# A change to a kernel

A Trainium2 kernel in Tile for eight cores. Each change is traced through the code before it is run; then its result is given, and at the end why.

## The inputs

From the reference program:

~~~python
kernel_name = 'mk_adj_preln_d2_adj_256_b15b07'
~~~

The reference program's inputs, by name, type and shape, before any split over the cores:

~~~text
x: bfloat16 [64, 256, 256]
adj: bfloat16 [64, 256, 256]
L0_gnn_w_se: bfloat16 [3, 256]
L0_gnn_b_se: bfloat16 [3]
L0_gnn_conv1_w: bfloat16 [256, 256, 1]
L0_gnn_bn1_g: bfloat16 [256]
L0_gnn_bn1_b: bfloat16 [256]
L0_gnn_bn1_m: bfloat16 [256]
L0_gnn_bn1_v: bfloat16 [256]
L0_gnn_conv2_w: bfloat16 [256, 256, 17]
L0_gnn_bn2_g: bfloat16 [256]
L0_gnn_bn2_b: bfloat16 [256]
L0_gnn_bn2_m: bfloat16 [256]
L0_gnn_bn2_v: bfloat16 [256]
L0_gnn_w_msg: bfloat16 [256, 256]
L0_gnn_b_msg: bfloat16 [256]
L0_gnn_w_ih: bfloat16 [768, 512]
L0_gnn_b_ih: bfloat16 [768]
L0_gnn_w_hh: bfloat16 [768, 256]
L0_gnn_b_hh: bfloat16 [768]
L1_gnn_weight: bfloat16 [512, 256]
L1_gnn_bias: bfloat16 [256]
~~~

## The kernel

This version passes the check below.

~~~python
import contextlib
from concourse import mybir, bass
from concourse.libnrt import PhysicalAddress, get_dma_mask_from_physical, logical_to_physical_core_id
AF = mybir.ActivationFunctionType
ALU = mybir.AluOpType
BF = mybir.dt.bfloat16
F32 = mybir.dt.float32
EPS = 1e-5
ARMS = 512
GROUPS = [list(range(8))]
O_W2, O_SL, O_IH, O_HH, O_US, O_X, O_D, O_E, O_UG, O_XC = 0, 4352, 0, 6144, 9472, 16640, 25344, 36224, 46016, 103360
def input_shard_spec():
    sh = ("core_a", "core_b", "hbm")
    return {"x": (sh, None, None), "adj": (sh, None, None), "L0_gnn_conv2_w": ("core_a", "hbm", None)}
def send_to_rank0(tc, cc, sem, dst, src):
    for arm in tc.SwitchCoreId([mybir.EngineType.Pool], n=ARMS):
        rank = arm.logical % 8
        to = logical_to_physical_core_id(arm.logical - rank, arm.node_id_4)
        pa = PhysicalAddress.from_phys(to, node_id=arm.node_id_4)
        cc.remote_dma(dst[:, rank], src, remote_sem=sem, pid=pa.pnc, routing_id=pa.rid,
                      dma_engine_mask=get_dma_mask_from_physical(arm.pa.phys, to))
        if rank == 0:
            peers = [logical_to_physical_core_id(arm.logical + r, arm.node_id_4) for r in range(8)]
            total = sum(bin(get_dma_mask_from_physical(p, to)).count("1") for p in peers)
            cc.wait_inc(sem, total, acquire=[dst])
class Stream:
    def __init__(self, gen, t0, t1, work, after=(), lag=0.0):
        self.gen, self.t0, self.t1, self.work = gen, t0, t1, work
        self.after, self.lag = after, lag
        self.spent = self.ready = 0.0
        self.end = None
    def due(self):
        return self.t0 + (self.t1 - self.t0) * self.spent / self.work
    def start(self):
        if any(a.end is None for a in self.after):
            return None
        return max([self.ready] + [a.end + self.lag for a in self.after])
def schedule(streams):
    now = 0.0
    live = list(streams)
    while live:
        starts = [(st.start(), st) for st in live]
        starts = [(t, st) for t, st in starts if t is not None]
        now = max(now, min(t for t, _ in starts))
        st = min((x for t, x in starts if t <= now), key=lambda x: x.due())
        try:
            cost, delay = next(st.gen)
            now += cost
            st.spent += cost
            st.ready = now + delay
        except StopIteration:
            st.end = max(st.ready, 0.0)
            live.remove(st)
def chain(*gs):
    for g in gs:
        yield from g
def drain(g):
    for _ in g:
        pass
def kernel(tc, ins, outs):
    nc = tc.nc
    x, adj, out = ins["x"], ins["adj"], outs[0]
    NS = 8
    NP = NS // 2
    U = 34
    L = 8 * U
    sub, add, mult = ALU.subtract, ALU.add, ALU.mult
    PE = mybir.EngineType.PE
    with contextlib.ExitStack() as stack:
        cst = stack.enter_context(tc.sbuf_pool(name="cst", bufs=1))
        wk = stack.enter_context(tc.sbuf_pool(name="wk", bufs=2))
        ps = stack.enter_context(tc.psum_pool(name="ps", bufs=1))
        ov = stack.enter_context(tc.sbuf_pool(name="ov", bufs=1))
        def mmt(name="mm"):
            return ps.tile([128, 512], F32, name=name, tag="mm", bufs=6)
        def tpt(name="tp"):
            return ps.tile([128, 1024], BF, name=name, tag="tp", bufs=2)
        idn = cst.tile([128, 128], BF, name="idn")
        mhalf = cst.tile([128, 4], F32, name="mhalf")
        x_sb = cst.tile([128, 16, 256], BF, name="x_sb")
        xr = x[:, :, :].rearrange("b (t p) d -> p (b t) d", p=128)
        ar = adj[:, :, :].rearrange("b (t p) d -> p (b t) d", p=128)
        w2 = ov.tile([128, 128, 17], BF, name="w2", offset=O_W2)
        vec = cst.tile([128, 32], BF, name="vec")
        vrow = {}
        for nm in ("bn1_v", "bn2_v", "bn1_g", "bn2_g", "bn1_m", "bn2_m", "bn1_b", "bn2_b", "b_ih", "b_hh"):
            vrow[nm] = 2 * len(vrow) if nm != "b_hh" else 22
        row = 28
        def vload(eng, nm):
            src = ins["L0_gnn_" + nm]
            n = src.shape[0] // 128
            eng.dma_start(out=vec[:, vrow[nm]:vrow[nm] + n], in_=src[:].rearrange("(r p) -> p r", p=128))
        w1 = cst.tile([128, 2, 256], BF, name="w1")
        wse = cst.tile([128, 256], BF, name="wse")
        bse = cst.tile([128, 3], BF, name="bse")
        wm = cst.tile([128, 2, 256], BF, name="wm")
        adj_sb = ov.tile([128, NP, 4, 256], BF, name="adj_sb", offset=O_XC)
        bmb = cst.tile([128, 256], BF, name="bmb")
        brow = cst.tile([128, 256], BF, name="brow")
        wih = ov.tile([128, 6, 512], BF, name="wih", offset=O_IH)
        whh = ov.tile([128, 6, 256], BF, name="whh", offset=O_HH)
        wl1 = cst.tile([128, 4, 256], BF, name="wl1")
        SLR = [ov.tile([128, 1280], BF, name="SLR%d" % h, offset=(O_SL, O_XC + 4096)[h]) for h in range(2)]
        SL = [t[:, 0:1024].rearrange("p (s t m) -> p s t m", s=4, t=2) for t in SLR]
        SR = [t[:, 1024:1280].rearrange("p (t s c) -> p t s c", t=2, s=4) for t in SLR]
        def xload(eng, a, b):
            eng.dma_start(out=x_sb[:, a:b, :], in_=xr[:, a:b, :])
        xload(nc.sync, 0, 4)
        vload(nc.scalar, "bn2_v")
        vload(nc.sync, "bn1_v")
        vload(nc.scalar, "bn2_g")
        xload(nc.sync, 4, 8)
        nc.scalar.dma_start(out=w1[:], in_=ins["L0_gnn_conv1_w"][:, :, :].rearrange("(t p) i k -> p t (i k)", p=128))
        nc.sync.dma_start(out=w2[:], in_=ins["L0_gnn_conv2_w"][:, :, :])
        vload(nc.scalar, "bn1_g")
        xload(nc.sync, 8, 16)
        for p in range(0, NP, 2):
            nc.sync.dma_start(out=adj_sb[:, p:p + 2].rearrange("p a t d -> p (a t) d"), in_=ar[:, 4 * p:4 * p + 8, :])
        nc.gpsimd.memset(idn[:], 0.0)
        nc.gpsimd.affine_select(out=idn[:], in_=idn[:], compare_op=ALU.not_equal, fill=1.0, base=0,
                                pattern=[[-1, 128]], channel_multiplier=1)
        nc.gpsimd.memset(mhalf[:], -0.5)
        nc.gpsimd.memset(wse[:], 0.0)
        nc.vector.memset(brow[:], 0.0)
        vload(nc.scalar, "b_ih")
        vload(nc.scalar, "b_hh")
        nc.scalar.dma_start(out=wse[0:3, :], in_=ins["L0_gnn_w_se"][:, :])
        for nm in ("bn1_m", "bn1_b", "bn2_m", "bn2_b"):
            vload(nc.gpsimd, nm)
        nc.scalar.dma_start(out=bse[:], in_=ins["L0_gnn_b_se"][:].unsqueeze(0).to_broadcast([128, 3]))
        nc.sync.dma_start(out=wm[:], in_=ins["L0_gnn_w_msg"][:, :].rearrange("(t p) i -> p t i", p=128))
        nc.sync.dma_start(out=bmb[:], in_=ins["L0_gnn_b_msg"][:].unsqueeze(0).to_broadcast([128, 256]))
        nc.sync.dma_start(out=brow[0:1, :], in_=ins["L1_gnn_bias"][:].unsqueeze(0))
        nc.vector.memset(SLR[0][:], 0.0)
        def late_loads():
            yield
            nc.sync.dma_start(out=wih[:], in_=ins["L0_gnn_w_ih"][:, :].rearrange("(t p) i -> p t i", p=128))
            nc.sync.dma_start(out=whh[:], in_=ins["L0_gnn_w_hh"][:, :].rearrange("(t p) i -> p t i", p=128))
            nc.sync.dma_start(out=wl1[:], in_=ins["L1_gnn_weight"][:, :].rearrange("(t p) i -> p t i", p=128))
        X = [ov.tile([128, 2, 4, L], BF, name="X%d" % h, offset=O_X + 4352 * h) for h in range(2)]
        D = ov.tile([128, 2, 10, L], BF, name="D", offset=O_D)
        E = ov.tile([128, 2, 9, L], BF, name="E", offset=O_E)
        e0 = cst.tile([128, 128], BF, name="e0")
        def diag(h):
            v = SLR[h][:, 0:1152].rearrange("p (s x) -> p s x", x=288)
            return v[:, :, 0:256].rearrange("p s (t m) -> p s t m", t=2)
        def ones(h):
            nc.gpsimd.memset(diag(h)[:, :, :, 9:11], 1.0)
            nc.gpsimd.memset(SR[h][:, :, :, 11:13], 1.0)
        def fills():
            for h in range(2):
                xv = X[h][:].rearrange("p e q (r u) -> p (e q r) u", u=U)
                nc.gpsimd.memset(xv[:, :, 0:1], 0.0)
                nc.gpsimd.memset(xv[:, :, U - 1:U], 0.0)
                if h == 0:
                    ones(0)
                yield
            nc.gpsimd.memset(e0[:], 0.0)
            nc.gpsimd.memset(e0[0:1, :], 1.0)
            yield
        P1 = tc.manual_schedule(engines={PE, mybir.EngineType.SP, mybir.EngineType.DVE, mybir.EngineType.Pool, mybir.EngineType.Activation})
        P1.__enter__()
        bnv = cst.tile([128, 4], F32, name="bnv")
        sc = cst.tile([128, 4], F32, name="sc")
        bi = cst.tile([128, 4], F32, name="bi")
        sco = cst.tile([128, 1], F32, name="sco")
        vT = cst.tile([128, 32], F32, name="vT")
        brz = cst.tile([128, 4], F32, name="brz")
        bih, bhh = vrow["b_ih"], vrow["b_hh"]
        pid = nc.vector.partition_id()
        spid = nc.sync.snap(nc.sync.partition_id())
        g8 = nc.vector.snap((pid % 4 // 2) * 8)
        ot = nc.vector.snap(pid // 4)
        def vectors():
            nc.vector.tensor_scalar(bnv[:], vec[:, 0:4], EPS, None, op0=add)
            nc.gpsimd.tensor_tensor(bnv[:], bnv[:], mhalf[:], op=ALU.pow)
            yield
            nc.vector.tensor_tensor(sc[:], bnv[:], vec[:, 4:8], op=mult)
            nc.vector.tensor_copy(sco[:], sc[:, bass.ds(ot + 2, 1)])
            yield
            nc.vector.tensor_tensor(bi[:], sc[:], vec[:, 8:12], op=mult)
            nc.vector.tensor_tensor(bi[:], vec[:, 12:16], bi[:], op=sub)
            yield
            nc.vector.tensor_copy(vT[:, bih:28], vec[:, bih:28])
            nc.vector.tensor_tensor(brz[:], vec[:, bih:bih + 4], vec[:, bhh:bhh + 4], op=add)
            yield
        US = ov.tile([128, 28, 128], BF, name="US", offset=O_US)
        CUT = (0, 3, 9, 19, 28)
        UG = [ov.tile([128, 8, 128 * (b - a)], BF, name="UG%d" % q, offset=O_UG + 2048 * a) for q, (a, b) in enumerate(zip(CUT, CUT[1:]))]
        SLOT = (16, 19, 22, 25, 9, 3, 6, 12, 0, 15)
        def cweights():
            w2c = wk.tile([128, 128, 8], BF, name="w2c", tag="gT")
            w2t = wk.tile([128, 128], BF, name="w2t", tag="pb")
            nc.vector.tensor_scalar(w2c[:], w2[:, :, bass.ds(g8, 8)], sco[:, 0:1], None, op0=mult)
            nc.vector.tensor_scalar(w2t[:], w2[:, :, 16], sco[:, 0:1], None, op0=mult)
            yield
            tp = tpt()
            for k in range(8):
                nc.tensor.transpose(tp[:, k * 128:(k + 1) * 128], w2c[:, :, k], idn[:])
            nc.scalar.activation(US[:, 16:28].rearrange("p (k x) o -> p x k o", x=3)[:, 0:2],
                                 tp[:].rearrange("p (x k o) -> p x k o", x=2, k=4), AF.Copy)
            tp = tpt()
            nc.tensor.transpose(tp[:, 0:128], w2t[:], idn[:])
            yield
            c6 = US[:, 16:28].rearrange("p (a x) o -> p a x o", x=6)
            c3 = US[:, 0:15].rearrange("p (a x) o -> p a x o", x=3)
            ctx = tc.collective(replica_groups=GROUPS, shared_outs=[u[:] for u in UG], sems=4, alternate_barrier_sems=True)
            cc = ctx.__enter__()
            def send(q):
                a, b = CUT[q], CUT[q + 1]
                cc.remote_dma_broadcast_einops(UG[q][:], US[:, a:b].rearrange("p k o -> p (k o)"),
                                               remote_sem=cc.sems[q], repeat="R p f -> S p R f")
            nc.vector.tensor_tensor(c3[:, 1:3, 0:2], US[:, 16:22].rearrange("p (a x) o -> p a x o", x=3)[:, :, 0:2],
                                    US[:, 22:28].rearrange("p (a x) o -> p a x o", x=3)[:, :, 0:2], op=add)
            nc.vector.tensor_tensor(US[:, 0:2], US[:, 3:5], US[:, 6:8], op=add)
            nc.vector.tensor_tensor(c3[:, 0:3, 2], c3[:, 0:3, 0], c3[:, 0:3, 1], op=add)
            send(0)
            yield
            send(1)
            nc.vector.tensor_copy(US[:, 15], tp[:, 0:128])
            nc.vector.tensor_tensor(c3[:, 3:5, 0:2], c6[:, :, 0:2], c6[:, :, 3:5], op=add)
            nc.vector.tensor_tensor(c3[:, 3:5, 2], c3[:, 3:5, 0], c3[:, 3:5, 1], op=add)
            t3 = US[:, 16:28].rearrange("p (a x) o -> p a x o", x=3)
            nc.vector.tensor_tensor(t3[:, :, 2], t3[:, :, 0], t3[:, :, 1], op=add)
            send(2)
            send(3)
            for q in range(4):
                cc.wait_inc(cc.sems[q], 16, acquire=[UG[q][:]])
            ctx.__exit__(None, None, None)
            yield
        def wmat(m, x, v, i, o):
            sl = SLOT[m] + x
            q = max(j for j in range(4) if CUT[j] <= sl)
            c = (sl - CUT[q]) * 128
            return UG[q][:, 4 * o + 2 * v + i, c:c + 128]
        def copy(eng, o, i):
            if eng is nc.scalar:
                nc.scalar.activation(o, i, AF.Copy)
            else:
                nc.vector.tensor_copy(o, i)
        def wtrans(dst, src, nk, no, engs):
            for k0 in range(nk):
                tp = tpt()
                for o in range(no):
                    nc.tensor.transpose(tp[:, o * 128:(o + 1) * 128], src[:, o, k0 * 128:(k0 + 1) * 128], idn[:])
                copy(engs[k0 % len(engs)], dst[:, k0, :], tp[:, 0:no * 128])
                yield 0.066 * no, 0.2
        w1T = cst.tile([128, 2, 256], BF, name="w1T")
        wmT = cst.tile([128, 2, 256], BF, name="wmT")
        wsT = cst.tile([128, 2, 4], BF, name="wsT")
        wihT = cst.tile([128, 4, 768], BF, name="wihT")
        whhT = cst.tile([128, 2, 768], BF, name="whhT")
        def ln_stats(src, t0, nt):
            g = ln_steps(src, t0, nt)
            next(g)
            return next(g)
        def ln_steps(src, t0, nt):
            st = wk.tile([128, 4, 6], F32, name="st")
            mv = wk.tile([128, 4, 2], F32, name="mv")
            rs = wk.tile([128, 4], F32, name="rs")
            for t in range(nt // 2):
                nc.vector.bn_stats(st[:, t, :], src[:, t0 + t, :])
            yield
            for t in range(nt // 2, nt):
                nc.vector.bn_stats(st[:, t, :], src[:, t0 + t, :])
            for t in range(nt):
                nc.vector.bn_aggr(mv[:, t, :], st[:, t, :])
            nc.vector.tensor_scalar(rs[:, 0:nt], mv[:, 0:nt, 1], EPS, None, op0=add)
            nc.gpsimd.tensor_tensor(rs[:, 0:nt], rs[:, 0:nt], mhalf[:, 0:nt], op=ALU.pow)
            yield mv, rs
        def ln_apply(src, dst, t0, nt, mv, rs, pool_tiles=(), act_tiles=()):
            if pool_tiles or act_tiles:
                nm = wk.tile([128, 4], F32, name="nm")
                nc.vector.scalar_tensor_tensor(nm[:, 0:nt], mv[:, 0:nt, 0], -1.0, rs[:, 0:nt], op0=mult, op1=mult)
            for t in range(nt):
                if t in pool_tiles:
                    nc.gpsimd.tensor_scalar(dst[:, t, :], src[:, t0 + t, :], rs[:, t:t + 1], nm[:, t:t + 1],
                                            op0=mult, op1=add)
                elif t in act_tiles:
                    nc.scalar.activation(dst[:, t, :], src[:, t0 + t, :], AF.Identity, scale=rs[:, t:t + 1], bias=nm[:, t:t + 1])
                else:
                    nc.vector.tensor_scalar(dst[:, t, :], src[:, t0 + t, :], mv[:, t, 0:1], rs[:, t:t + 1], op0=sub, op1=mult)
        hT = [cst.tile([128, 2, 1024], BF, name="hT%d" % h) for h in range(2)]
        def head(p):
            lg = ln_steps(x_sb, 4 * p, 4)
            next(lg)
            if p == 1:
                yield
            mv, rs = next(lg)
            yield
            xn = wk.tile([128, 4, 256], BF, name="xn", tag="f32")
            ln_apply(x_sb, xn, 4 * p, 4, mv, rs, pool_tiles=(3,), act_tiles=(2,))
            yield
            tp = tpt()
            for i in range(2):
                for t in range(4):
                    nc.tensor.transpose(tp[:, i * 512 + t * 128:i * 512 + (t + 1) * 128], xn[:, t, i * 128:(i + 1) * 128], idn[:])
            if p == 1:
                nc.vector.tensor_scalar(hT[p // 2][:, :, (p % 2) * 512:(p % 2 + 1) * 512], tp[:].rearrange("p (i n) -> p i n", i=2), 0.0, None, op0=ALU.max)
            else:
                nc.scalar.activation(hT[p // 2][:, :, (p % 2) * 512:(p % 2 + 1) * 512], tp[:].rearrange("p (i n) -> p i n", i=2), AF.Relu)
            yield 0.5, 1.3
            for o in range(2):
                acc = mmt()
                for k in range(2):
                    nc.tensor.matmul(acc[:], w1T[:, k, o * 128:(o + 1) * 128], hT[p // 2][:, k, (p % 2) * 512:(p % 2 + 1) * 512],
                                     start=(k == 0), stop=(k == 1))
                s0 = 2 * (p % 2)
                nc.scalar.activation(X[p // 2][:].rearrange("p e q (i s u) -> p (e q) i s u", i=2, s=4)[:, :, o, s0:s0 + 2, 1:33],
                                     acc[:].rearrange("p (s u r) -> p r s u", s=2, r=8), AF.Relu,
                                     bias=bi[:, o:o + 1], scale=sc[:, o:o + 1])
            yield 1.05, 1.5
        def xform(h):
            V, G = nc.vector, nc.gpsimd
            xt = X[h]
            def nx(t, a, n):
                f = t[:].rearrange("p e q n -> p (e q n)")[:, a * L + 1:(a + n) * L + 1]
                return f.rearrange("p (a n) -> p a n", a=n)
            def bc(ap, n):
                return ap.unsqueeze(1).to_broadcast([128, n, L])
            def tt(eng, o, a, b):
                eng.tensor_tensor(o, a, b, op=sub)
            def ee(eng, a, b):
                tt(eng, E[:, 0, a - 1:b - 1], D[:, 0, a:b], D[:, 1, a:b])
                n = (b - a) * L - 1
                de, do, eo = (t.rearrange("p a n -> p (a n)") for t in (D[:, 0], D[:, 1], E[:, 1]))
                tt(eng, eo[:, (a - 1) * L:(a - 1) * L + n], de[:, a * L + 1:a * L + 1 + n], do[:, a * L:a * L + n])
            tt(V, E[:, 0, 0], xt[:, 0, 3], xt[:, 1, 3])
            tt(V, E[:, 1, 0:1], nx(xt, 3, 1), xt[:, 1, 3:4])
            tt(G, D[:, :, 4], xt[:, :, 1], xt[:, :, 3])
            tt(V, D[:, :, 2], xt[:, :, 2], xt[:, :, 3])
            ee(V, 2, 3)
            yield
            tt(V, D[:, 0, 3:6:2], xt[:, 1, 0:2], bc(xt[:, 0, 3], 2))
            tt(V, D[:, 1, 3:6:2], nx(xt, 0, 2), bc(xt[:, 1, 3], 2))
            tt(G, D[:, :, 0], xt[:, :, 0], xt[:, :, 1])
            tt(G, D[:, :, 1], xt[:, :, 2], xt[:, :, 1])
            ee(V, 3, 6)
            yield
            tt(V, D[:, :, 6:8], D[:, :, 0:2], D[:, :, 2:4])
            tt(V, D[:, 0, 8:10], D[:, 1, 0:2], D[:, 0, 2:4])
            tt(V, D[:, 1, 8:10], nx(D, 0, 2), D[:, 1, 2:4])
            ee(V, 6, 10)
            yield
        adjT = cst.tile([128, NS, 2, 256], BF, name="adjT")
        xnT = [cst.tile([128, 2, 1024], BF, name="xnT%d" % h) for h in range(2)]
        SLT = cst.tile([128, NS, 2, 128], BF, name="SLT")
        SRT = cst.tile([128, 2, 256], BF, name="SRT")
        def sprep(h):
            if h == 1:
                nc.vector.memset(SLR[1][:], 0.0)
                ones(1)
                yield 0.0, 0.0
            sp = mmt("sp")
            for j in range(8):
                c = j * 128
                for k in range(2):
                    nc.tensor.matmul(sp[:, j * 4:j * 4 + 4], hT[h][:, k, c:c + 128], wsT[:, k, :],
                                     start=(j == 0 and k == 0), stop=(j == 7 and k == 1), skip_group_check=True)
            s32 = wk.tile([128, 8, 3], F32, name="s32")
            nc.vector.tensor_tensor(s32[:], sp[:, 0:32].rearrange("p (j c) -> p j c", c=4)[:, :, 0:3],
                                    bse[:].unsqueeze(1).to_broadcast([128, 8, 3]), op=add)
            hl = wk.tile([128, 8, 8], BF, name="hl")
            sq = wk.tile([128, 8, 3], F32, name="sq")
            nsq = wk.tile([128, 8], F32, name="nsq")
            nc.vector.tensor_copy(hl[:, :, 0:3], s32[:])
            nc.vector.tensor_tensor(hl[:, :, 3:6], s32[:], hl[:, :, 0:3], op=sub)
            nc.vector.tensor_tensor(sq[:], s32[:], s32[:], op=mult)
            nc.vector.tensor_reduce(nsq[:], sq[:], axis=mybir.AxisListType.X, op=add, negate=True)
            nc.vector.tensor_copy(hl[:, :, 6], nsq[:])
            nc.vector.tensor_tensor(hl[:, :, 7], nsq[:], hl[:, :, 6], op=sub)
            hv = hl[:].rearrange("p (s t) c -> p s t c", t=2)
            R = SR[h].rearrange("p t s c -> p s t c")
            Lt = diag(h)
            nc.gpsimd.tensor_copy(R[:, :, :, 0:6], hv[:, :, :, 0:6])
            nc.gpsimd.tensor_copy(R[:, :, :, 6:9], hv[:, :, :, 0:3])
            nc.gpsimd.tensor_copy(R[:, :, :, 9:11], hv[:, :, :, 6:8])
            nc.gpsimd.tensor_scalar(Lt[:, :, :, 0:3], hv[:, :, :, 0:3], 2.0, None, op0=mult)
            nc.gpsimd.tensor_scalar(Lt[:, :, :, 3:9], hv[:, :, :, 0:6], 2.0, None, op0=mult)
            nc.gpsimd.tensor_copy(Lt[:, :, :, 11:13], hv[:, :, :, 6:8])
            yield 0.45, 5.0
            tp = tpt()
            for t in range(2):
                nc.tensor.transpose(tp[:, t * 128:(t + 1) * 128], SR[h][:, t].rearrange("p s c -> p (s c)"), idn[:])
            nc.vector.tensor_copy(SRT[:, h, :], tp[:, 0:256])
            tp = tpt()
            for s in range(4):
                for t in range(2):
                    c = (s * 2 + t) * 128
                    nc.tensor.transpose(tp[:, c:c + 128], SL[h][:, s, t, :], idn[:])
            nc.vector.tensor_copy(SLT[:, 4 * h:4 * h + 4, :, :].rearrange("p s t m -> p (s t m)"), tp[:])
            yield 0.66, 1.2
        def adjt(p):
            tp = tpt()
            for s in range(2):
                for m in range(2):
                    for n in range(2):
                        c = s * 512 + m * 256 + n * 128
                        nc.tensor.transpose(tp[:, c:c + 128], adj_sb[:, p, s * 2 + n, m * 128:(m + 1) * 128], idn[:])
            copy(nc.scalar, adjT[:, 2 * p:2 * p + 2, :, :].rearrange("p s m n -> p (s m n)"), tp[:])
            yield 0.53, 1.2
        def mp(p):
            AT = wk.tile([128, 2, 2, 256], BF, name="AT", tag="gT")
            msg = wk.tile([128, 2, 2, 256], BF, name="msg", tag="h2")
            for s in range(2):
                b = 2 * p + s
                dp = mmt("dp")
                for m in range(2):
                    nc.tensor.matmul(dp[:, m * 256:(m + 1) * 256], SLT[:, b, m, :], SRT[:, b // 4, :],
                                     start=(m == 0), stop=(m == 1), skip_group_check=True)
                nc.scalar.activation(AT[:, s, :, :].rearrange("p m n -> p (m n)"), dp[:], AF.Exp)
                nc.vector.tensor_tensor(AT[:, s], AT[:, s], adjT[:, b], op=mult)
                mg = mmt("mg")
                for m in range(2):
                    o = mg[:, m * 256:(m + 1) * 256]
                    for k in range(2):
                        c = b % 4 * 256 + m * 128
                        nc.tensor.matmul(o, hT[b // 4][:, k, c:c + 128], wmT[:, k, :], start=(m == 0 and k == 0), stop=(m == 1 and k == 1),
                                         skip_group_check=True)
                nc.vector.tensor_tensor(msg[:, s], mg[:].rearrange("p (m d) -> p m d", m=2),
                                        bmb[:].unsqueeze(1).to_broadcast([128, 2, 256]), op=add)
                mf = msg[:, s].rearrange("p m d -> p (m d)")
                nc.vector.tensor_scalar(mf, mf, 0.0, None, op0=ALU.max)
                yield 0.8, 0.0 if s == 0 else 2.5
            for d in range(2):
                xp = mmt("xp")
                for s in range(2):
                    for m in range(2):
                        nc.tensor.matmul(xp[:, s * 256:(s + 1) * 256], msg[:, s, m, d * 128:(d + 1) * 128], AT[:, s, m, :],
                                         start=(s == 0 and m == 0), stop=(s == 1 and m == 1), skip_group_check=True)
                copy(nc.scalar, xnT[p // 2][:, d, (p % 2) * 512:(p % 2 + 1) * 512], xp[:])
            yield 1.05, 0.7
        xcT = [ov.tile([128, 2, 1024], BF, name="xcT%d" % h, offset=O_XC + 4096 * h) for h in range(2)]
        def conv(h):
            xv = X[h][:].rearrange("p e q (i s u) -> p e q i s u", i=2, s=4)
            dv = D[:].rearrange("p e a (i s u) -> p e a i s u", i=2, s=4)
            evv = E[:].rearrange("p e a (i s u) -> p e a i s u", i=2, s=4)
            VI = [(v, i) for v in range(2) for i in range(2)]
            def shared(m, j):
                acc = mmt()
                odd = xv[:, 1, 3] if j == 0 else dv[:, 1, j + 1]
                for o in range(2):
                    for n, (v, i) in enumerate(VI):
                        nc.tensor.matmul(acc[:, o * 128:(o + 1) * 128], wmat(m, 2, v, i, o), odd[:, i, :, v:v + 32],
                                         start=(o == 0 and n == 0), stop=(o == 1 and n == 3), skip_group_check=True)
                return acc[:, 0:256]
            def comp(m, j, tap16=False):
                acc = mmt()
                for o in range(2):
                    for e in range(2):
                        for n, (v, i) in enumerate(VI):
                            nc.tensor.matmul(acc[:, o * 256 + e * 128:o * 256 + (e + 1) * 128], wmat(m, e, v, i, o), evv[:, e, j, i, :, v:v + 32],
                                             start=(o == 0 and e == 0 and n == 0), stop=(not tap16 and o == 1 and e == 1 and n == 3),
                                             skip_group_check=True)
                    if tap16:
                        for i in range(2):
                            nc.tensor.matmul(acc[:, o * 256:(o + 1) * 256], wmat(9, 0, 0, i, o), xv[:, :, m, i, :, 2:34].rearrange("p e s u -> p e s u"),
                                             start=False, stop=(o == 1 and i == 1), skip_group_check=True)
                    if o == 0:
                        yield 0.53 + 0.26 * tap16, 0.0
                return acc
            def s2(t):
                return t.rearrange("p (o n) -> p o n", o=2)
            def small(name):
                return wk.tile([128, 256], BF, name=name, bufs=1)
            e11 = wk.tile([128, 256], F32, name="e11", tag="sx", bufs=2)
            nc.scalar.activation(e11[:], shared(8, 0), AF.Copy)
            p11 = yield from comp(8, 0)
            s11 = wk.tile([128, 512], F32, name="s11", tag="f32")
            for o in range(2):
                nc.scalar.activation(s11[:, o * 256:(o + 1) * 256], p11[:, o * 256:(o + 1) * 256], AF.Identity, bias=bi[:, 2 + o:3 + o])
            yield 1.1, 0.0
            z, ea = [], []
            for m, j in ((5, 1), (6, 2)):
                t = small("ea%d" % j)
                nc.vector.tensor_tensor(t[:], shared(m, j), e11[:], op=add)
                ea.append(t)
                p = yield from comp(m, j)
                t = wk.tile([128, 512], BF, name="z%d" % j, bufs=1)
                nc.vector.tensor_tensor(t[:], p[:], s11[:], op=add)
                z.append(t)
                yield 1.1, 0.0
            hv = hT[h][:].rearrange("p o (n e q) -> p o q e n", e=2, q=4)
            ws, ec = [], []
            for m, j in ((4, 3), (7, 4)):
                ed = shared(m, j)
                for k in range(2):
                    t = small("ec%d" % (2 * (j - 3) + k))
                    nc.vector.tensor_tensor(t[:], ed, ea[k][:], op=add)
                    ec.append(t)
                p = yield from comp(m, j)
                sx = wk.tile([128, 512], BF, name="sx", bufs=2)
                nc.scalar.activation(sx[:], p[:], AF.Copy)
                for k in range(2):
                    w = wk.tile([128, 512], BF, name="w", bufs=4)
                    nc.gpsimd.tensor_tensor(w[:].rearrange("p (o e n) -> p o e n", o=2, e=2), sx[:].rearrange("p (o e n) -> p o e n", o=2, e=2),
                                            hv[:, :, 2 * (j - 3) + k], op=add)
                    nc.vector.tensor_tensor(w[:], w[:], z[k][:], op=add)
                    ws.append(w)
                yield 1.1, 0.0
            for c in range(4):
                ed = shared(c, 5 + c)
                w, t = ws[c], ec[c]
                nc.vector.tensor_tensor(t[:], ed, t[:], op=add)
                wv = w[:].rearrange("p (o e n) -> p o e n", o=2, e=2)
                nc.vector.tensor_tensor(wv, wv, s2(t[:]).unsqueeze(2).to_broadcast([128, 2, 2, 128]), op=add)
                acc = yield from comp(c, 5 + c, True)
                y = wk.tile([128, 512], BF, name="y")
                nc.vector.tensor_tensor(y[:], acc[:], w[:], op=add)
                nc.scalar.activation(xcT[h][:].rearrange("p o (n e q) -> p q o e n", e=2, q=4)[:, c],
                                     y[:].rearrange("p (o e n) -> p o e n", o=2, e=2), AF.Relu)
                yield 1.33, 0.0
        every = [ov.tile([128, 8, 512], BF, name="ev%d" % b, offset=8192 * b) for b in range(NS)]
        GT = {}
        CC = {}
        def cc_of(g):
            if g not in CC:
                if g - 1 in CC:
                    CC[g - 1][0].__exit__(None, None, None)
                ctx = tc.collective(replica_groups=GROUPS, shared_outs=[e[:] for e in every[GRP[g][0]:GRP[g][1]]], sems=GRP[g][1] - GRP[g][0],
                                    alternate_barrier_sems=True)
                CC[g] = (ctx, ctx.__enter__())
            return CC[g][1]
        GRP = ((0, 2), (2, 8))
        def gates(grp):
            w = 256 * len(grp)
            h = grp[0] // 4
            N = slice(grp[0] % 4 * 256, grp[0] % 4 * 256 + w)
            hp = [(whhT, k, hT[h][:, k, N]) for k in range(2)]
            xnp_ = [(wihT, 2 + k, xnT[h][:, k, N]) for k in range(2)]
            xcp = [(wihT, k, xcT[h][:, k, N]) for k in range(2)]
            gT = wk.tile([128, 2, 512], BF, name="gT")
            for j, b in enumerate(grp):
                GT[b] = (gT, j)
            def gate(c0, parts):
                acc = mmt()
                n = len(parts)
                for j, (wt, kt, rhs) in enumerate(parts):
                    nc.tensor.matmul(acc[:, 0:w], wt[:, kt, c0:c0 + 128], rhs, start=(j == 0), stop=(j == n - 1))
                return acc[:, 0:w]
            def tmp(name, dt=BF, tag=None):
                return wk.tile([128, 512], dt, name=name, tag=tag or name)[:, 0:w]
            for o in range(2):
                pr = gate(o * 128, hp + xnp_ + xcp)
                r = tmp("r")
                nc.scalar.activation(r, pr, AF.Sigmoid, bias=brz[:, o:o + 1])
                yield 1.58 * len(grp) / 2, 0.0
                pg = gate(512 + o * 128, hp)
                q = tmp("q")
                nc.vector.scalar_tensor_tensor(q, pg, vT[:, bhh + 4 + o:bhh + 5 + o], r, op0=add, op1=mult)
                pn = gate(512 + o * 128, xnp_ + xcp)
                npre = tmp("npre", F32, "f32")
                nc.vector.tensor_tensor(npre, pn, q, op=add)
                nn = tmp("nn")
                nc.scalar.activation(nn, npre, AF.Tanh, bias=vT[:, bih + 4 + o:bih + 5 + o])
                yield 1.58 * len(grp) / 2, 0.0
                pz = gate(256 + o * 128, hp + xnp_ + xcp)
                z = tmp("z", tag="r")
                nc.scalar.activation(z, pz, AF.Sigmoid, bias=brz[:, 2 + o:3 + o])
                d = tmp("d", tag="q")
                ee = nc.gpsimd if grp[0] == 0 else nc.vector
                ee.tensor_tensor(d, hT[h][:, o, N], nn, op=sub)
                ee.tensor_tensor(d, d, z, op=mult)
                ee.tensor_tensor(gT[:, o, 0:w], d, nn, op=add)
                yield 1.58 * len(grp) / 2, 0.0 if o == 0 else 6.0 if grp[0] == 0 else 3.0 if len(grp) == 2 else 2.4
        def post(b):
            gT, j = GT[b]
            g = 0 if b < GRP[0][1] else 1
            cc = cc_of(g)
            sem = cc.sems[b - GRP[g][0]]
            tp = tpt()
            for t in range(2):
                for o in range(2):
                    nc.tensor.transpose(tp[:, t * 256 + o * 128:t * 256 + (o + 1) * 128],
                                        gT[:, o, j * 256 + t * 128:j * 256 + (t + 1) * 128], idn[:])
            x1 = wk.tile([128, 2, 256], BF, name="x1", bufs=4)
            nc.vector.tensor_tensor(x1[:], tp[:, 0:512].rearrange("p (t d) -> p t d", t=2), x_sb[:, 2 * b:2 * b + 2, :], op=add)
            xn = wk.tile([128, 2, 256], BF, name="xn2", tag="y")
            ln_apply(x1, xn, 0, 2, *ln_stats(x1, 0, 2))
            yield 0.26, 4.8
            tp = tpt()
            for i in range(2):
                for t in range(2):
                    nc.tensor.transpose(tp[:, i * 256 + t * 128:i * 256 + (t + 1) * 128], xn[:, t, i * 128:(i + 1) * 128], idn[:])
            h2 = wk.tile([128, 2, 256], BF, name="h2", bufs=3, tag="h2s")
            nc.scalar.activation(h2[:].rearrange("p i n -> p (i n)"), tp[:, 0:512], AF.Relu)
            yield 0.26, 1.0
            pp = mmt()
            for m in range(2):
                for k in range(2):
                    nc.tensor.matmul(pp[:, m * 256:(m + 1) * 256], h2[:, k, m * 128:(m + 1) * 128],
                                     wl1[:, 2 + k, :], start=(m == 0 and k == 0), stop=(m == 1 and k == 1), skip_group_check=True)
            pb = wk.tile([128, 2, 256], BF, name="pb")
            nc.scalar.activation(pb[:].rearrange("p m f -> p (m f)"), pp[:], AF.Copy)
            po = mmt()
            for n in range(2):
                o = po[:, n * 256:(n + 1) * 256]
                nc.tensor.matmul(o, e0[:], brow[:], start=(n == 0), stop=False, skip_group_check=True)
                for k in range(2):
                    nc.tensor.matmul(o, h2[:, k, n * 128:(n + 1) * 128], wl1[:, k, :], start=False, stop=False, skip_group_check=True)
            yield 1.31, 0.0
            for n in range(2):
                o = po[:, n * 256:(n + 1) * 256]
                for m in range(2):
                    nc.tensor.matmul(o, adjT[:, b, m, n * 128:(n + 1) * 128], pb[:, m, :], start=False,
                                     stop=(n == 1 and m == 1), skip_group_check=True)
            res = wk.tile([128, 512], BF, name="res", bufs=3)
            nc.vector.scalar_tensor_tensor(res[:], po[:], 0.0, x1[:].rearrange("p t d -> p (t d)"), op0=ALU.max, op1=add)
            ev = every[b]
            send_to_rank0(tc, cc, sem, ev[:], res[:])
            dst = out[:, :, :].rearrange("(r b) (t p) d -> p r b t d", r=8, p=128)[:, :, b]
            with tc.If(spid == 0):
                for t in range(2):
                    nc.sync.dma_start(out=dst[:, :, t], in_=ev[:, :, t * 256:(t + 1) * 256])
            yield 0.53, 0.0
        def wst():
            tp = tpt()
            for k in range(2):
                nc.tensor.transpose(tp[:, k * 128:(k + 1) * 128], wse[:, k * 128:(k + 1) * 128], idn[:])
            nc.vector.tensor_copy(wsT[:], tp[:, 0:256].rearrange("p (k c) -> p k c", k=2)[:, :, 0:4])
            yield 0.2, 0.4
        def xformb():
            drain(xform(1))
            yield 0.0, 0.0
        v, cw, h0, h1 = vectors(), cweights(), head(0), head(1)
        tr = wtrans(w1T, w1, 2, 2, [nc.scalar])
        tw_ = wtrans(wmT, wm, 2, 2, [nc.scalar])
        h2_, h3_ = head(2), head(3)
        fl, ws_, xf, ca, sp0 = fills(), wst(), xform(0), conv(0), sprep(0)
        next(v)
        next(h0)
        next(v)
        drain(tr)
        next(h1)
        next(h0)
        next(cw)
        next(fl)
        next(h1)
        next(h0)
        next(cw)
        next(h1)
        next(v)
        next(cw)
        next(h0)
        next(h1)
        next(cw)
        next(h1)
        drain(fl)
        drain(v)
        drain(ws_)
        next(xf)
        next(sp0)
        for _ in range(2):
            next(ca)
        drain(tw_)
        drain(chain(adjt(0), adjt(1)))
        next(xf)
        next(h2_)
        for _ in range(2):
            next(ca)
        next(sp0)
        next(h2_)
        drain(chain(adjt(2), adjt(3)))
        for _ in range(2):
            next(ca)
        next(h2_)
        next(xf)
        drain(late_loads())
        next(h3_)
        next(h3_)
        P1.__exit__(None, None, None)
        stack.enter_context(tc.manual_schedule(engines={PE}))
        S = Stream
        def pause(t):
            yield 0.0, t
        cA = S(ca, 1, 18, 13.0)
        pre = S(chain(h2_, pause(3.5), h3_), 0, 6, 3)
        m0 = S(mp(0), 0, 8, 2.65)
        m1 = S(mp(1), 2, 10, 2.65)
        preB = S(sprep(1), 6, 10, 1.1, [pre])
        xB = S(xformb(), 18, 18, 1, [pre, cA])
        m2 = S(mp(2), 16, 22, 2.65, [pre, preB])
        m3 = S(mp(3), 17, 23, 2.65, [pre, preB])
        w = S(chain(pause(12.0), wtrans(whhT, whh, 2, 6, [nc.scalar]), wtrans(wihT, wih, 4, 6, [nc.scalar])), 18, 22, 2.4)
        cB = S(conv(1), 26, 57, 18.5, [cA, xB], 6.0)
        ph2 = [cA, m0, m1, m2, m3, w]
        g0 = S(gates([0, 1]), 22, 38, 9.5, ph2, 1.5)
        g1 = S(gates([2, 3]), 40, 60, 9.5, [g0], -6.0)
        p = [S(post(0), 40, 42, 2.4, [g0]), S(post(1), 42, 44, 2.4, [g0])]
        p += [S(post(2), 87, 91, 2.4, [g1, *p]), S(post(3), 90, 94, 2.4, [g1, *p])]
        g2 = S(gates([4, 5]), 86, 96, 9.5, [cB, g1, m2, m3, *p[:2]], -2.5)
        g3 = S(gates([6]), 90, 95, 4.75, [g2], -3.0)
        g4 = S(gates([7]), 95, 100, 4.75, [g3], -2.4)
        p += [S(post(4), 90, 98, 2.4, [g2, *p[:2]]), S(post(5), 93, 103, 2.4, [g2, *p[:2]])]
        p += [S(post(6), 95, 155, 2.4, [g3, *p[:2]])]
        p += [S(post(7), 88, 90, 2.4, [g4, *p[:2]])]
        schedule([pre, m0, m1, cA, xB, preB, m2, m3, w, cB, g0, g1, g2, g3, g4, *p])
        CC[1][0].__exit__(None, None, None)
~~~

## The check

Each version is built for the chip and then run in the instruction-level simulator with its race detector on. The run must end, and the outputs must be finite and agree with the reference within bounds. A version can fail by a data race, a semaphore race, a deadlock, NaN or inf, wrong values, a read of memory that it has not written, or a refusal by the build. The simulator fills memory that was never written with NaN and refuses most reads of bytes that still belong to an earlier tile. Tile gives a tile its slot at its first write; tiles of one tag take their slots in the order in which the code first writes them, while other ready work may be reordered; a deadlock over slots is found when the kernel is built.

## Change 1, to the kernel above

~~~diff
--- before.py
+++ after.py
@@ -8,10 +8,11 @@
 EPS = 1e-5
 ARMS = 512
 GROUPS = [list(range(8))]
-O_W2, O_SL, O_IH, O_HH, O_US, O_X, O_D, O_E, O_UG, O_XC = 0, 4352, 0, 6144, 9472, 16640, 25344, 36224, 46016, 103360
+O_W2, O_SL, O_GS, O_US, O_X, O_D, O_E, O_UG, O_XC = 0, 4352, 6912, 8448, 15616, 24320, 35200, 44992, 102336
 def input_shard_spec():
     sh = ("core_a", "core_b", "hbm")
-    return {"x": (sh, None, None), "adj": (sh, None, None), "L0_gnn_conv2_w": ("core_a", "hbm", None)}
+    return {"x": (sh, None, None), "adj": (sh, None, None), "L0_gnn_conv2_w": ("core_a", "hbm", None),
+            "L0_gnn_w_ih": ("core_a", ("core_b", "hbm")), "L0_gnn_w_hh": ("core_a", "core_b")}
 def send_to_rank0(tc, cc, sem, dst, src):
     for arm in tc.SwitchCoreId([mybir.EngineType.Pool], n=ARMS):
         rank = arm.logical % 8
@@ -90,15 +91,14 @@
             src = ins["L0_gnn_" + nm]
             n = src.shape[0] // 128
             eng.dma_start(out=vec[:, vrow[nm]:vrow[nm] + n], in_=src[:].rearrange("(r p) -> p r", p=128))
-        w1 = cst.tile([128, 2, 256], BF, name="w1")
-        wse = cst.tile([128, 256], BF, name="wse")
+        w1 = ov.tile([128, 2, 256], BF, name="w1", offset=O_D)
+        wse = ov.tile([128, 256], BF, name="wse", offset=O_E + 8704)
         bse = cst.tile([128, 3], BF, name="bse")
-        wm = cst.tile([128, 2, 256], BF, name="wm")
+        wm = ov.tile([128, 2, 256], BF, name="wm", offset=O_E + 7680)
         adj_sb = ov.tile([128, NP, 4, 256], BF, name="adj_sb", offset=O_XC)
         bmb = cst.tile([128, 256], BF, name="bmb")
         brow = cst.tile([128, 256], BF, name="brow")
-        wih = ov.tile([128, 6, 512], BF, name="wih", offset=O_IH)
-        whh = ov.tile([128, 6, 256], BF, name="whh", offset=O_HH)
+        wg = ov.tile([128, 2, 3, 128], BF, name="wg", offset=O_D + 8704)
         wl1 = cst.tile([128, 4, 256], BF, name="wl1")
         SLR = [ov.tile([128, 1280], BF, name="SLR%d" % h, offset=(O_SL, O_XC + 4096)[h]) for h in range(2)]
         SL = [t[:, 0:1024].rearrange("p (s t m) -> p s t m", s=4, t=2) for t in SLR]
@@ -128,14 +128,14 @@
         for nm in ("bn1_m", "bn1_b", "bn2_m", "bn2_b"):
             vload(nc.gpsimd, nm)
         nc.scalar.dma_start(out=bse[:], in_=ins["L0_gnn_b_se"][:].unsqueeze(0).to_broadcast([128, 3]))
+        for j, nm in enumerate(("w_ih", "w_hh")):
+            nc.sync.dma_start(out=wg[:, j], in_=ins["L0_gnn_" + nm][:, :].rearrange("(t p) i -> p t i", p=128))
         nc.sync.dma_start(out=wm[:], in_=ins["L0_gnn_w_msg"][:, :].rearrange("(t p) i -> p t i", p=128))
         nc.sync.dma_start(out=bmb[:], in_=ins["L0_gnn_b_msg"][:].unsqueeze(0).to_broadcast([128, 256]))
         nc.sync.dma_start(out=brow[0:1, :], in_=ins["L1_gnn_bias"][:].unsqueeze(0))
         nc.vector.memset(SLR[0][:], 0.0)
         def late_loads():
             yield
-            nc.sync.dma_start(out=wih[:], in_=ins["L0_gnn_w_ih"][:, :].rearrange("(t p) i -> p t i", p=128))
-            nc.sync.dma_start(out=whh[:], in_=ins["L0_gnn_w_hh"][:, :].rearrange("(t p) i -> p t i", p=128))
             nc.sync.dma_start(out=wl1[:], in_=ins["L1_gnn_weight"][:, :].rearrange("(t p) i -> p t i", p=128))
         X = [ov.tile([128, 2, 4, L], BF, name="X%d" % h, offset=O_X + 4352 * h) for h in range(2)]
         D = ov.tile([128, 2, 10, L], BF, name="D", offset=O_D)
@@ -188,6 +188,12 @@
         CUT = (0, 3, 9, 19, 28)
         UG = [ov.tile([128, 8, 128 * (b - a)], BF, name="UG%d" % q, offset=O_UG + 2048 * a) for q, (a, b) in enumerate(zip(CUT, CUT[1:]))]
         SLOT = (16, 19, 22, 25, 9, 3, 6, 12, 0, 15)
+        GS = ov.tile([128, 768], BF, name="GS", offset=O_GS)
+        G = cst.tile([128, 8, 768], BF, name="G")
+        def wihT(k, c):
+            return G[:, 4 * (c // 384) + k, c % 384:c % 384 + 128]
+        def whhT(k, c):
+            return G[:, 4 * (c // 384) + 2 * k, 384 + c % 384:512 + c % 384]
         def cweights():
             w2c = wk.tile([128, 128, 8], BF, name="w2c", tag="gT")
             w2t = wk.tile([128, 128], BF, name="w2t", tag="pb")
@@ -204,7 +210,7 @@
             yield
             c6 = US[:, 16:28].rearrange("p (a x) o -> p a x o", x=6)
             c3 = US[:, 0:15].rearrange("p (a x) o -> p a x o", x=3)
-            ctx = tc.collective(replica_groups=GROUPS, shared_outs=[u[:] for u in UG], sems=4, alternate_barrier_sems=True)
+            ctx = tc.collective(replica_groups=GROUPS, shared_outs=[u[:] for u in UG] + [G[:]], sems=5, alternate_barrier_sems=True)
             cc = ctx.__enter__()
             def send(q):
                 a, b = CUT[q], CUT[q + 1]
@@ -226,6 +232,13 @@
             send(3)
             for q in range(4):
                 cc.wait_inc(cc.sems[q], 16, acquire=[UG[q][:]])
+            yield
+            tp = tpt()
+            for j in range(6):
+                nc.tensor.transpose(tp[:, j * 128:(j + 1) * 128], wg[:, j // 3, j % 3], idn[:])
+            nc.vector.tensor_copy(GS[:], tp[:, 0:768])
+            cc.remote_dma_broadcast_einops(G[:], GS[:], remote_sem=cc.sems[4], repeat="R p f -> S p R f")
+            cc.wait_inc(cc.sems[4], 16, acquire=[G[:]])
             ctx.__exit__(None, None, None)
             yield
         def wmat(m, x, v, i, o):
@@ -248,8 +261,6 @@
         w1T = cst.tile([128, 2, 256], BF, name="w1T")
         wmT = cst.tile([128, 2, 256], BF, name="wmT")
         wsT = cst.tile([128, 2, 4], BF, name="wsT")
-        wihT = cst.tile([128, 4, 768], BF, name="wihT")
-        whhT = cst.tile([128, 2, 768], BF, name="whhT")
         def ln_stats(src, t0, nt):
             g = ln_steps(src, t0, nt)
             next(g)
@@ -536,7 +547,7 @@
                 acc = mmt()
                 n = len(parts)
                 for j, (wt, kt, rhs) in enumerate(parts):
-                    nc.tensor.matmul(acc[:, 0:w], wt[:, kt, c0:c0 + 128], rhs, start=(j == 0), stop=(j == n - 1))
+                    nc.tensor.matmul(acc[:, 0:w], wt(kt, c0), rhs, start=(j == 0), stop=(j == n - 1))
                 return acc[:, 0:w]
             def tmp(name, dt=BF, tag=None):
                 return wk.tile([128, 512], dt, name=name, tag=tag or name)[:, 0:w]
@@ -659,6 +670,7 @@
         for _ in range(2):
             next(ca)
         next(sp0)
+        drain(cw)
         next(h2_)
         drain(chain(adjt(2), adjt(3)))
         for _ in range(2):
@@ -681,9 +693,8 @@
         xB = S(xformb(), 18, 18, 1, [pre, cA])
         m2 = S(mp(2), 16, 22, 2.65, [pre, preB])
         m3 = S(mp(3), 17, 23, 2.65, [pre, preB])
-        w = S(chain(pause(12.0), wtrans(whhT, whh, 2, 6, [nc.scalar]), wtrans(wihT, wih, 4, 6, [nc.scalar])), 18, 22, 2.4)
         cB = S(conv(1), 26, 57, 18.5, [cA, xB], 6.0)
-        ph2 = [cA, m0, m1, m2, m3, w]
+        ph2 = [cA, m0, m1, m2, m3]
         g0 = S(gates([0, 1]), 22, 38, 9.5, ph2, 1.5)
         g1 = S(gates([2, 3]), 40, 60, 9.5, [g0], -6.0)
         p = [S(post(0), 40, 42, 2.4, [g0]), S(post(1), 42, 44, 2.4, [g0])]
@@ -694,5 +705,5 @@
         p += [S(post(4), 90, 98, 2.4, [g2, *p[:2]]), S(post(5), 93, 103, 2.4, [g2, *p[:2]])]
         p += [S(post(6), 95, 155, 2.4, [g3, *p[:2]])]
         p += [S(post(7), 88, 90, 2.4, [g4, *p[:2]])]
-        schedule([pre, m0, m1, cA, xB, preB, m2, m3, w, cB, g0, g1, g2, g3, g4, *p])
+        schedule([pre, m0, m1, cA, xB, preB, m2, m3, cB, g0, g1, g2, g3, g4, *p])
         CC[1][0].__exit__(None, None, None)
~~~

### Trace

1. Hunks in order.
- Offsets: O_IH and O_HH go, O_GS = 6912 comes in, and O_US, O_X, O_D, O_E, O_UG, O_XC each fall by 1024. The shard spec gains w_ih and w_hh.
- `w1`, `wse`, `wm` move from `cst` into `ov`, over D and E. `wih`/`whh` become `wg` at O_D + 8704.
- Two loads of `wg` are added on SP, and the late loads of the gate weights go.
- `GS` (ov), `G` (cst) and the functions `wihT`, `whhT` are added.
- The first collective gains `G` and a fifth semaphore. `cweights` gains a yield, six transposes, a copy, a broadcast and a wait.
- The tiles `wihT`/`whhT` go. `gate` calls `wt(kt, c0)`.
- `drain(cw)` follows the second `next(sp0)`. Stream `w` leaves the schedule and `ph2`.

2. Layout in bytes: w2 0–4352, SLR0 to 6912, GS to 8448, US to 15616, X0 to 19968, X1 to 24320, D to 35200, E to 44992, UG to 102336, adj_sb to 110528. Each size matches its shape (D is 2·10·272·2 = 10880, E is 9792, GS is 1536). `ov` shrinks by 1024. `cst` loses 1024+512+1024+6144+3072 = 11776 and gains 8·768·2 = 12288, so +512. The total falls by 512, and space closes.

3. Shards. Existing code indexes `UG` with `4 * o + 2 * v + i`, where o comes from `pid // 4`, v from `pid % 4 // 2`, and i is the hbm half of conv2_w. So rank = 4·core_a + 2·core_b + hbm. The w_ih shard is 384 rows by 512/4 = 128 columns, with column block 2·core_b + hbm. The w_hh shard is 384 by 256/2 = 128, with block core_b. Both fit `wg[:, j]` of [128, 3, 128].

4. Does the lookup agree? Transpose j writes `tp[:, j * 128:(j + 1) * 128]` from `wg[:, j // 3, j % 3]`: w_ih fills columns 0–383 of GS, w_hh 384–767. `wihT(k, c)` reads block 4·(c//384)+k at c%384. For c = 0, k = 0 that is rank 0, column 0; for c = 256, k = 3, rank 3, columns 256–383; for c = 640, k = 3, rank 7, columns 256–383. `whhT(1, 640)` reads rank 4+2 = 6, columns 640–767, which is core_b = 1. The gates ask w_ih k = 0, 1 for xcT and 2, 3 for xnT, as before. Values agree.

5. Names. `xform` binds its own `V, G = nc.vector, nc.gpsimd`, which is local to that function. `cweights` and the lookups see the tile `G`. No clash.

6. Generator count. `cweights` formerly yielded four times, and `next(cw)` appears four times. Now the fourth yield follows the four UG waits, and `drain(cw)` runs the rest, including `ctx.__exit__`. Conv reads UG after its waits, though before the collective is left; `post` likewise reads `ev` after its wait and leaves later. The fifth semaphore has one broadcast and one wait of 16, the form used for UG. No increment is shared.

7. Can the late broadcast stall? Pool waits for G after all eight cores send. A send needs the GS copy on DVE, which needs six transposes on PE. Earlier PE work needs UG, whose waits already stand earlier on Pool. Nothing before the send needs G, whose first reader is `gates`. `tp` takes 768 of 1024 bf16 columns in one bank; GS is read from PSUM by DVE, which is legal. The two tp slots are evacuated in code order by DVE before the next use. That closes.

8. Overlays whose readers precede. `w1` lies in D bytes 0–1024; `drain(tr)` precedes `next(xf)`. `wse` lies in E bytes 8704–9216; `drain(ws_)` also precedes it. Both are finished before any D or E write.

9. `wm` and `wg` are harder. First `next(xf)` writes D and E, while `drain(tw_)` reads `wm` after it and `drain(cw)` reads `wg` after even the second. Do written bytes collide? `wm` occupies E elements 3840–4351. The odd half begins at 2448, so these are rows 5.1 to 7 of E[:, 1]. Step one writes rows 0 and 1; step two, through `ee(V, 3, 6)`, rows 2–4 and at most element 3806. Rows 5–8 come with `ee(V, 6, 10)` in step three, after `drain(tw_)`.

10. `wg` occupies D elements 4352–5119. The odd half begins at 2720, so these are rows 6 to 8.8 of D[:, 1]. Step one writes rows 2 and 4, step two rows 0, 1, 3, 5. Rows 6–9 come in step three, `tt(V, D[:, :, 6:8], ...)`, and that third `next(xf)` stands after `drain(cw)`. At byte level every read of `wg` and `wm` precedes the overwrite in code.

11. Would whole-tile ownership break it? If D or E had to own all its bytes at its first write, D would wait for PE reads of `wg`, which stand behind conv matmuls. Those read `E[:, e, j]` for j = 0, so E waiting on `wm` would close a cycle on PE. The code that decides how offset tiles claim bytes is left out. These tiles have fixed offsets and need no slot, and the printed accesses are disjoint at every point; the risk stays open but is not shown.

12. Do early conv steps read unwritten rows? The four `next(ca)` before `drain(cw)` cover j = 0 and 1; the next two cover j = 2. They read X, E rows 0–2 and D rows 2 and 3, all written by step two.

13. `ev1` covers 8192–16384 and now also X0's first 768 bytes. X0 is read by `conv(0)` and `xform(0)`. `post(0)` follows g0, and g0 follows `ph2`, which keeps cA. conv(1) uses X1 at 19968, above ev1. The entry into the collective comes after each core's last use in code.

14. Removing `w` can start g0 earlier. `ev2`–`ev7` reach 65536, over X1, D, E and some of UG, so `cB` must be emitted before `post(2)`. cB's yields have zero delay, and its due time ends at 57 against 87 for `post(2)`. `post(2)` must also wait for g1, which starts after g0, by which time cB has started. The order holds. `gT` has two slots: g2 waits for `*p[:2]`, and posts 2 and 3 (due 87, 90) stand close to g3 (due 90), as before.

15. Weighing. Layout, shard indices, semaphore and generator counts agree. The riskiest new access is the transpose of `wg` inside live D; it is closed at byte level by `drain(cw)` standing before the last `next(xf)`. The remaining doubt is whole-tile claiming of overlays, which would appear as a deadlock at build. The forecast is a pass, with deadlock next.

Verdict before the run: it passes the check (chance of passing: 62 in 100).

### Result

The version deadlocked.

~~~text
concourse.bass_interp.DeadlockException: Deadlock detected!
Tile SLR1_121 (needed by I-840, InstMemset from kernel.py::362) is waiting for a slot of tag 'offset=106432 bytes=2560 bufs=1 align_bytes=32' of pool 'ov' (bufs=1); live tiles on the bytes of that tag's free slots: adj_sb_115.
Tile E_157 (needed by I-337, InstTensorTensor from kernel.py::333) is waiting for a slot of tag 'offset=35200 bytes=9792 bufs=1 align_bytes=32' of pool 'ov' (bufs=1); live tiles on the bytes of that tag's free slots: wm_114.
Tile D_156 (needed by I-339, InstTensorTensor from kernel.py::333) is waiting for a slot of tag 'offset=24320 bytes=10880 bufs=1 align_bytes=32' of pool 'ov' (bufs=1); live tiles on the bytes of that tag's free slots: wg_118.
If tiles on the same bytes must be live at the same time, give one of them other bytes, for example with offset= or a larger ring window.
Core 0, ins I-338, InstTensorTensor from kernel.py::333 deadlocked waiting for instruction I-337, InstTensorTensor from kernel.py::333 to start in instruction I-338
Core 0, ins I-340, InstTensorTensor from kernel.py::333 deadlocked waiting for instruction I-338, InstTensorTensor from kernel.py::333 to start in instruction I-340
Core 0, ins I-361, InstTensorTensor from kernel.py::372 deadlocked waiting for instruction I-342, InstTensorTensor from kernel.py::333 to start in instruction I-361
Core 0, ins I-365, InstTensorCopy from kernel.py::377 deadlocked waiting for instruction I-361, InstTensorTensor from kernel.py::372 to complete in instruction I-365
Core 0, ins I-366, InstTensorTensor from kernel.py::378 deadlocked waiting for instruction I-361, InstTensorTensor from kernel.py::372 to complete in instruction I-366
Core 0, ins I-366, InstTensorTensor from kernel.py::378 deadlocked waiting for instruction I-365, InstTensorCopy from kernel.py::377 to complete in instruction I-366
Core 0, ins I-367, InstTensorTensor from kernel.py::37
~~~

## Trying a fix

Step 11 found it: E_157 waits for wm_114 and D_156 for wg_118, and I-337 and I-339 hold the queues before those tiles' last PE reads. Both tiles need bytes free until then; w2's, dead after w2t, fit 1536 + 1024, with the loads placed after that read.

~~~diff
--- before.py
+++ after.py
@@ -95,9 +95,9 @@
         wse = ov.tile([128, 256], BF, name="wse", offset=O_E + 8704)
         bse = cst.tile([128, 3], BF, name="bse")
-        wm = ov.tile([128, 2, 256], BF, name="wm", offset=O_E + 7680)
+        wm = ov.tile([128, 2, 256], BF, name="wm", offset=O_W2 + 1536)
         adj_sb = ov.tile([128, NP, 4, 256], BF, name="adj_sb", offset=O_XC)
         bmb = cst.tile([128, 256], BF, name="bmb")
         brow = cst.tile([128, 256], BF, name="brow")
-        wg = ov.tile([128, 2, 3, 128], BF, name="wg", offset=O_D + 8704)
+        wg = ov.tile([128, 2, 3, 128], BF, name="wg", offset=O_W2)
         wl1 = cst.tile([128, 4, 256], BF, name="wl1")
         SLR = [ov.tile([128, 1280], BF, name="SLR%d" % h, offset=(O_SL, O_XC + 4096)[h]) for h in range(2)]
@@ -129,7 +129,4 @@
             vload(nc.gpsimd, nm)
         nc.scalar.dma_start(out=bse[:], in_=ins["L0_gnn_b_se"][:].unsqueeze(0).to_broadcast([128, 3]))
-        for j, nm in enumerate(("w_ih", "w_hh")):
-            nc.sync.dma_start(out=wg[:, j], in_=ins["L0_gnn_" + nm][:, :].rearrange("(t p) i -> p t i", p=128))
-        nc.sync.dma_start(out=wm[:], in_=ins["L0_gnn_w_msg"][:, :].rearrange("(t p) i -> p t i", p=128))
         nc.sync.dma_start(out=bmb[:], in_=ins["L0_gnn_b_msg"][:].unsqueeze(0).to_broadcast([128, 256]))
         nc.sync.dma_start(out=brow[0:1, :], in_=ins["L1_gnn_bias"][:].unsqueeze(0))
@@ -200,4 +197,7 @@
             nc.vector.tensor_scalar(w2c[:], w2[:, :, bass.ds(g8, 8)], sco[:, 0:1], None, op0=mult)
             nc.vector.tensor_scalar(w2t[:], w2[:, :, 16], sco[:, 0:1], None, op0=mult)
+            nc.sync.dma_start(out=wm[:], in_=ins["L0_gnn_w_msg"][:, :].rearrange("(t p) i -> p t i", p=128))
+            for j, nm in enumerate(("w_ih", "w_hh")):
+                nc.sync.dma_start(out=wg[:, j], in_=ins["L0_gnn_" + nm][:, :].rearrange("(t p) i -> p t i", p=128))
             yield
             tp = tpt()
~~~

`wg` takes bytes 0–1536 and `wm` 1536–2560, inside w2's 4352 and below SLR0, so D and E wait only for `w1` and `wse`, whose reads precede the first `next(xf)`. The loads follow w2's last read on a queue that nothing earlier needs. The next owner, `ev0`, comes after both readers, and the pool does not grow. The remaining risk is a fault in the new G broadcast or the altered gate order that the deadlock hid. Chance of passing: 83 in 100.

The patched version passed the check.

The run confirms that both waits end once `wm` and `wg` leave E and D; the patched version was not run on a chip. The patch cures the fault and keeps the change, but gives up that placement and the early loads: both now wait for the reads of `w2`. The two moves were not tested apart. "hold the queues" is inexact: I-339 is on Pool, and the last PE reads stand behind conv's matmuls. Draining `tw_` and `cw` before the first `next(xf)` is another place to mend.

## Why change 1 failed

The deciding rule, confirmed by the message: an `ov` tile takes its slot on all its bytes at its first write, and waits while an earlier tile is live on any of them. P1 lists PE and DVE among its engines, so their written order holds. E's first write waits for the PE transposes that read `wm`; these stand on PE behind conv's matmuls, which read E, and that closes the cycle. The reads of `wg`, for which D waits, stand further back on PE. `SLR1_121` waits only as a consequence: the transposes that read `adj_sb` stand behind the same matmuls, and the passing version has that overlay too. Before the change, `wm` lay in `cst` and `wg` did not exist, so `drain(tw_)` after the first `next(ca)` calls was harmless.

On a chip. The build stops while the instructions are being ordered, so no program exists and nothing reaches a chip.

The trace in hindsight. Step 11 went wrong. It named the cycle, then set it aside with "These tiles have fixed offsets and need no slot". The check states that a tile gets its slot at its first write and that most reads of an earlier tile's bytes are refused; nothing exempts tiles with `offset=`.

Steps 9 and 10 had correct element counts but tested the wrong thing: which rows of E and D are written before `drain(tw_)` and `drain(cw)`, instead of when E and D are first written at all. Step 15 repeats that test "at byte level" and keeps whole-tile claiming only as a doubt. Step 7 also wrongly puts the waits for UG and G on Pool: by default `cc.wait_inc` executes nothing and holds no engine, and this core's later reads and writes of the acquired buffers wait for the count. That error plays no part in this failure.

The printed calls were enough: `next(xf)` comes first, then `next(ca)`, then `drain(tw_)`, and `drain(cw)` later still. Step 8 applied the right test to `w1` and `wse`, whose readers do finish before `next(xf)`; the patched version leaves both in place and passes.

To carry over. When a change overlays a short-lived tile on part of a larger `offset=` tile, check that its last reader can finish while the larger tile's first write, to whichever row, is still waiting. The reader must neither depend on work that needs the larger tile nor sit behind such work on an in-order engine. Disjoint rows do not help.
